# Moving the accumulator drain and its partial sums from ScalarE and GpSimd to VectorE, with a shorter closing sequence

A Trainium2 kernel in raw Bass, reviewed for correctness before it was run.

## The reference

~~~python
import numpy as np
import jax
import jax.numpy as jnp
def _softmax(x, axis=-1):
    return jax.nn.softmax(x, axis=axis)
def _gelu(x):
    return jax.nn.gelu(x, approximate=True)
def _silu(x):
    return jax.nn.silu(x)
def _sigmoid(x):
    return jax.nn.sigmoid(x)
def _layernorm(x, axis=-1, eps=1e-05):
    m = jnp.mean(x, axis=axis, keepdims=True)
    v = jnp.var(x, axis=axis, keepdims=True)
    return (x - m) / jnp.sqrt(v + eps)
def _scatter_add(tgt, idx, src, axis=0):
    return tgt.at[idx].add(src)
def _segment_sum(src, seg, n):
    return jax.ops.segment_sum(src, seg, n)
kernel_name = 'mk_adj_resnorm_d1_adj_r2_20b569'
def setup_inputs(seed: int=0):
    np.random.seed(seed)
    _w = jnp.asarray
    def _rec_inputs():
        import jax
        import jax.numpy as jnp
        _gk = jax.random.key(seed)
        x = 0.0002141 + 1 * jax.random.normal(jax.random.fold_in(_gk, 1), (8192, 128), jnp.float32)
        _a = jax.random.bernoulli(jax.random.fold_in(_gk, 2), 0.000976562, (8192, 8192))
        _a = jnp.logical_or(_a, jnp.swapaxes(_a, -1, -2))
        _a = jnp.logical_or(_a, jnp.eye(8192, dtype=bool))
        adj = _a.astype(jnp.int32)
        return (x, adj)
    x, adj = _rec_inputs()
    def _L0_gnn_setup():
        import jax, jax.numpy as jnp
        import numpy as np
        N, IN_DIM, OUT_DIM, K = (3072, 128, 32, 4)
        NEG_SLOPE = 0.2
        key = jax.random.key(seed)
        k1, k2, k3, k4 = jax.random.split(key, 4)
        h = jax.random.normal(k1, (N, IN_DIM), dtype=jnp.float32)
        adj = jax.random.randint(k2, (N, N), 0, 2, dtype=jnp.int32)
        W = jax.random.normal(k3, (OUT_DIM * K, IN_DIM), dtype=jnp.float32) * (1.414 / np.sqrt(IN_DIM))
        a = jax.random.normal(k4, (K, 2 * OUT_DIM), dtype=jnp.float32) * (1.414 / np.sqrt(OUT_DIM))
        return {'h': h, 'adj': adj, 'W': W, 'a': a}
    _L0_gnn_all = _L0_gnn_setup()
    _L0_gnn_in = {k: v for k, v in _L0_gnn_all.items() if k in ('W', 'a')}
    del _L0_gnn_all
    return {'x': x, 'adj': adj, 'L0_gnn_W': _L0_gnn_in['W'], 'L0_gnn_a': _L0_gnn_in['a']}
def reference(x, adj, L0_gnn_W, L0_gnn_a):
    import jax
    import jax.numpy as jnp
    def _L0_gnn_ref(h, adj, W, a):
        import jax, jax.numpy as jnp
        import numpy as np
        N, IN_DIM, OUT_DIM, K = (3072, 128, 32, 4)
        NEG_SLOPE = 0.2
        n = h.shape[0]
        Wh = (h @ W.T).reshape(n, K, OUT_DIM).transpose(1, 0, 2)
        a1 = a[:, :OUT_DIM]
        a2 = a[:, OUT_DIM:]
        score_src = jnp.einsum('knd,kd->kn', Wh, a1)[:, :, None]
        score_dst = jnp.einsum('knd,kd->kn', Wh, a2)[:, None, :]
        e = jax.nn.leaky_relu(score_src + score_dst, NEG_SLOPE)
        e = jnp.where((adj == 0)[None, :, :], -jnp.inf, e)
        alpha = jax.nn.softmax(e, axis=-1)
        alpha = jnp.nan_to_num(alpha, nan=0.0)
        h_prime = jnp.einsum('kij,kjd->kid', alpha, Wh)
        return h_prime.transpose(1, 0, 2).reshape(n, K * OUT_DIM)
    x = _layernorm(x + _L0_gnn_ref(x, adj, L0_gnn_W, L0_gnn_a), axis=-1)
    return x
_drawn_inputs = setup_inputs
def setup_inputs(seed=0):
    import zlib
    import numpy as np
    out = dict(_drawn_inputs(seed))
    spreads = {}
    factors = {}
    for name, (base, spread) in spreads.items():
        noise = np.random.default_rng([zlib.crc32(name.encode()), seed]).standard_normal(out[name].shape)
        drawn = base * np.exp(spread * noise) if base else spread * noise
        out[name] = jnp.asarray(drawn.astype(out[name].dtype))
    for name, factor in factors.items():
        out[name] = (out[name] * factor).astype(out[name].dtype)
    return out
~~~

## The kernel before

This version passed the check below.

~~~python
from contextlib import ExitStack
import concourse.bass as bass
from concourse import mybir
def gat_layernorm(nc, x, adj, W, a, out):
    fp32, bf16, fp16, i32 = mybir.dt.float32, mybir.dt.bfloat16, mybir.dt.float16, mybir.dt.int32
    u8, i8, fp8 = mybir.dt.uint8, mybir.dt.int8, mybir.dt.float8e4
    ALU = mybir.AluOpType
    ACT = mybir.ActivationFunctionType
    AX = mybir.AxisListType
    P = 128
    N, D_IN = x.shape
    HEADS, D_OUT = a.shape[0], a.shape[1] // 2
    D_ALL = HEADS * D_OUT
    SLOPE, EPS = 0.2, 1e-5
    STEEP = 2.0 ** 40
    EXPONENT_BITS = 0x7F800000
    TINY = 1e-37
    ONES = 0x01010101
    U, E = 2, 2
    IB = U * E
    ROWS = IB * P
    GROUPS = N // ROWS
    QUADS = N // ROWS
    JB = N // P
    XT = N // ROWS
    NA = 4
    N8 = 2
    NS = 4
    NL = 2
    WORDS = ROWS * IB // 4
    HC = D_OUT + 1
    BP, FP = 3, 2
    BC, FC = BP * HC, FP * HC
    CH = BC + FC
    CHUNKS = IB * HEADS
    PER_BANK = 512 // CH
    BANKS = -(-CHUNKS // PER_BANK)
    USED = PER_BANK * CH
    PC = D_ALL + 2 * HEADS
    TJ = 512 // (HEADS * HC)
    UNITS = -(-JB // TJ)
    NU = BANKS // 2
    NX = 4
    DVE_TILES = [(3, 3), (2, 3)]
    POOL_TILES = [(3, 2), (2, 2), (1, 2), (3, 1), (2, 1)]
    ACT_TILES = [(n, h) for n in range(IB) for h in range(HEADS) if (n, h) not in DVE_TILES + POOL_TILES]
    ctx = ExitStack()
    with ctx:
        def sb(name, shape, dt):
            return ctx.enter_context(nc.sbuf_tensor(name, shape, dt))
        def sem(name):
            return ctx.enter_context(nc.semaphore(name))
        G_words = sb("G", [P, JB, HEADS * BC], bf16)
        G = G_words[:, :, :].rearrange("p j (h s c) -> p j h s c", h=HEADS, s=BP)
        F = sb("F", [P, JB, HEADS, FP, HC], fp16)
        s_all = sb("s_all", [P, 2, HEADS, ROWS], fp32)
        adj_t = sb("adj_t", [P, NA, IB, ROWS], i32)
        edge = sb("edge", [P, N8, IB, ROWS], i8)
        step = sb("step", [P, NS, HEADS, WORDS], i32)
        rest = sb("rest", [P, NL, HEADS, WORDS], i32)
        xr = sb("xr", [P, 2, IB, D_IN], fp32)
        res, y = xr[:, 0], xr[:, 1]
        edge16 = edge[:, :, :, :].bitcast(bf16)
        step_u8, step_f8, rest_f8 = (
            t[:, :, :, :].bitcast(dt).rearrange("p n h (u i e) -> p n h u i e", u=U, e=E)
            for t, dt in ((step, u8), (step, fp8), (rest, fp8)))
        S_words = step[:, :, :, :].rearrange("p n h w -> p (n h w)").bitcast(fp32)
        w_sb, identf, proj = S_words[:, 0:D_IN], S_words[:, D_IN:D_IN + P], S_words[:, D_IN + P:D_IN + P + PC]
        a_blk = sb("a_blk", [P, 2 * HEADS], fp32)
        identb = sb("identb", [P, P], bf16)
        zeros = sb("zeros", [P, 2], bf16)
        a_col = sb("a_col", [P, 2], fp32)
        sd = sb("sd", [P, 2, JB, HEADS], fp32)
        d_steep, d_neg = sd[:, 0], sd[:, 1]
        x_sb = adj_t[:, :, :, :].rearrange("p n b r -> p (n b r)").bitcast(fp32).rearrange(
            "p (t b f) -> p t b f", t=XT, b=IB)
        Bv, Fv = (s_all[:, 1, h, 0:JB * HEADS].rearrange("p (j h) -> p j h", h=HEADS) for h in range(2))
        alpha = sb("alpha", [P, JB, HEADS], fp32)
        beta = sb("beta", [P, JB, HEADS], fp32)
        d_part = sb("d_part", [P, HEADS], fp32)
        d_max = sb("d_max", [P, HEADS], fp32)
        wh_part = sb("wh_part", [P, 2 * XT], fp32)
        wh_big = sb("wh_big", [P, 2], fp32)
        sigma = sb("sigma", [P, 2], fp32)
        late = sb("late", [P, CHUNKS * CH], fp32)
        xT = late[:, 0:NX * ROWS].rearrange("p (n r) -> p n r", n=NX)
        zs = late[:, 0:JB * HEADS].rearrange("p (j h) -> p j h", h=HEADS)
        left = late[:, JB * HEADS:JB * HEADS + NU * TJ * HEADS * HC].rearrange("p (n j h c) -> p n j h c", n=NU, h=HEADS, c=HC)
        s_rows = late[:, NX * ROWS:NX * ROWS + 2 * P].rearrange("p (n r) -> p n r", n=2)
        acc_sb = late[:, :].rearrange("p (k c) -> p k c", c=CH)
        rden = sb("rden", [P, IB, HEADS], fp32)
        stats = sb("stats", [P, IB, 6], fp32)
        mv = sb("mv", [P, IB, 2], fp32)
        rstd = sb("rstd", [P, IB], fp32)
        eps_t = sb("eps_t", [P, 1], fp32)
        shift = sb("shift", [P, IB], fp32)
        half_t = sb("half_t", [P, IB], fp32)
        Wh = G_words[:, :, :].bitcast(fp32)[:, :, 0:HEADS * HC].rearrange("p j (h c) -> p j h c", h=HEADS)
        bank = [ctx.enter_context(nc.psum_tensor(f"bank{n}", [P, 512], fp32)) for n in range(8)]
        acc, tr = bank[0:BANKS], bank[BANKS:8]
        wide_G, wide_F = ([acc[2 * n + k][:, 0:TJ * HEADS * HC].rearrange("p (j h c) -> p j h c", h=HEADS, c=HC)
                           for n in range(NU)] for k in range(2))
        edgeT16 = [t[:, :].bitcast(bf16).rearrange("p (u i) -> p u i", u=U) for t in tr]
        edgeT8 = [t[:, :].bitcast(i8).rearrange("p (u i e) -> p u i e", u=U, e=E) for t in tr]
        edgeT = [t[:, :].bitcast(i32).unsqueeze(1).to_broadcast([P, HEADS, WORDS]) for t in tr]
        sT = nc.dram_tensor("sT_scratch", [HEADS, N], fp32, kind="Internal").ap()
        x_v = x.rearrange("(t u p e) f -> t p u e f", u=U, p=P, e=E)
        o_v = out.rearrange("(t u p e) f -> t p u e f", u=U, p=P, e=E)
        adj_v = adj.rearrange("(g u p e) (q n) -> g q p u e n", u=U, p=P, e=E, n=ROWS)
        sT_v = sT.rearrange("h (t n) -> t h n", n=ROWS)
        sT_rows = sT.rearrange("h (n j p) -> n j h p", n=2, p=P)
        def blocks(t):
            return t.rearrange("p (u e) f -> p u e f", u=U)
        consts_set = sem("consts_set")
        w_loaded = sem("w_loaded")
        a_set = sem("a_set")
        x_loaded = [sem(f"x_loaded{n}") for n in range(XT)]
        xT_psum = sem("xT_psum")
        xT_copied = sem("xT_copied")
        wT_psum = sem("wT_psum")
        proj_set = sem("proj_set")
        wh_psum = sem("wh_psum")
        wh_copied = sem("wh_copied")
        sT_psum = sem("sT_psum")
        s_copied = sem("s_copied")
        s_stored = sem("s_stored")
        s_loaded = [sem(f"s_loaded{n}") for n in range(2)]
        d_part_set = sem("d_part_set")
        d_max_set = sem("d_max_set")
        args_set = sem("args_set")
        d_set = sem("d_set")
        exps_set = sem("exps_set")
        wide_set = sem("wide_set")
        G0_set = sem("G0_set")
        F0_set = sem("F0_set")
        left_set = sem("left_set")
        G1_set = sem("G1_set")
        G2_set = sem("G2_set")
        f_set = sem("f_set")
        adj_loaded = [sem(f"adj_loaded{n}") for n in range(NA)]
        edge_set = sem("edge_set")
        transposed = sem("transposed")
        act_compared = sem("act_compared")
        pool_compared = sem("pool_compared")
        dve_compared = sem("dve_compared")
        step_set = sem("step_set")
        rest_set = sem("rest_set")
        rest_done = sem("rest_done")
        acc_done = sem("acc_done")
        acc_act = sem("acc_act")
        res_loaded = sem("res_loaded")
        var_set = sem("var_set")
        low_set = sem("low_set")
        top_set = sem("top_set")
        rden_set = sem("rden_set")
        sum_set = sem("sum_set")
        rstd_set = sem("rstd_set")
        shift_set = sem("shift_set")
        y_set = sem("y_set")
        stored = sem("stored")
        dve_chain = sem("dve_chain")
        def chunks_of(b):
            return min(PER_BANK, CHUNKS - b * PER_BANK)
        def quad_no(g, q):
            return g * QUADS + q
        def unit(m):
            return slice(m * TJ, min(m * TJ + TJ, JB))
        def at(eng, n):
            return n if isinstance(n, int) else eng.snap(n)
        block = ctx.enter_context(nc.Block())
        LEAD = 4
        CLOSING = (2, 3, 4, 5, 6, 7, 9, 10)
        S_QUADS = (6, 8, 10, 12)
        SCALED = 15
        def done(n):
            return n + LEAD
        @block.sync
        def _(sync):
            sync.sem_inc(stored, 16 * LEAD)
            sync.dma_start(w_sb, W[:, :]).then_inc(w_loaded, 16)
            for side in range(2):
                sync.dma_start(a_col[:, side:side + 1], a[:, side * D_OUT:(side + 1) * D_OUT].rearrange("h (c o) -> h c o", o=1)
                               ).then_inc(w_loaded, 16)
            for t in range(XT):
                sync.dma_start(blocks(x_sb[:, t]), x_v[t]).then_inc(x_loaded[t], 16)
            def load_s(g, n, h):
                src = sT_v[g, h:h + 1].unsqueeze(0).to_broadcast([P, 1, ROWS])
                sync.dma_start(s_all[:, n, h:h + 1], src).then_inc(s_loaded[n], 16)
            def load_adj(g, q):
                k = quad_no(g, q)
                if k < NA:
                    sync.wait_ge(xT_psum, (k + 1) * XT // NA)
                else:
                    sync.wait_ge(edge_set, k - NA + 1)
                for u in range(U):
                    sync.dma_start(adj_t[:, q % NA, u * E:(u + 1) * E], adj_v[g, q, :, u]).then_inc(adj_loaded[q % NA], 16)
            def store_rows(g):
                sync.wait_ge(y_set, done(g + 1))
                sync.dma_start(o_v[g], blocks(y)).then_inc(stored, 16)
            def load_rows(g):
                sync.dma_start(blocks(res), x_v[g]).then_inc(res_loaded, 16)
            for g in range(GROUPS):
                for q in range(QUADS):
                    load_adj(g, q)
                    if g == 0 and q + 1 == NA:
                        for n in range(2):
                            sync.wait_ge(s_copied, n + 1)
                            sync.dma_start(sT_rows[n], s_rows[:, n]).then_inc(s_stored, 16)
                        sync.wait_ge(s_stored, 32)
                        for h in range(HEADS):
                            load_s(0, 0, h)
                    if q == 4 and g > 0:
                        if g > 1:
                            store_rows(g - 2)
                        load_rows(g - 1)
                    if q in S_QUADS and g + 1 < GROUPS:
                        if g == 0:
                            sync.wait_ge(wide_set, UNITS)
                        else:
                            sync.wait_ge(rest_done, quad_no(g, 0))
                        load_s(g + 1, (g + 1) % 2, S_QUADS.index(q))
            store_rows(GROUPS - 2)
            load_rows(GROUPS - 1)
            store_rows(GROUPS - 1)
            sync.wait_ge(stored, 16 * done(GROUPS))
        @block.gpsimd
        def _(pool):
            nc.gpsimd.memset(a_blk[:, :], 0.0)
            nc.gpsimd.memset(zeros[:, :], 0.0)
            nc.gpsimd.memset(eps_t[:, :], EPS)
            nc.gpsimd.memset(half_t[:, :], -0.5)
            nc.gpsimd.memset(Wh[:, :, :, D_OUT], 1.0)
            nc.gpsimd.memset(identb[:, :], 0.0)
            nc.gpsimd.memset(identf, 0.0).then_inc(consts_set, 1)
            pool.wait_ge(consts_set, 1)
            nc.gpsimd.affine_select(out=identb[:, :], in_=identb[:, :], compare_op=ALU.not_equal, fill=1.0,
                                    base=0, pattern=[[-1, P]], channel_multiplier=1).then_inc(consts_set, 1)
            nc.gpsimd.affine_select(out=identf, in_=identf, compare_op=ALU.not_equal, fill=1.0,
                                    base=0, pattern=[[-1, P]], channel_multiplier=1).then_inc(consts_set, 1)
            def take_edges(k):
                pool.wait_ge(adj_loaded[k % NA], 16 * U * (k // NA + 1))
                if k >= N8:
                    pool.wait_ge(transposed, k - N8 + 1)
                nc.gpsimd.tensor_scalar(edge[:, k % N8], adj_t[:, k % NA], 1.0, -1.0, ALU.min, ALU.max).then_inc(edge_set, 1)
            def close(g, part):
                top, low = acc_sb[:, :, 0:HC], acc_sb[:, :, BC:BC + HC]
                def per_row(v, width):
                    return v.rearrange("p b h -> p (b h)").unsqueeze(2).to_broadcast([P, CHUNKS, width])
                rows = slice(g * IB, (g + 1) * IB)
                if part == 0:
                    pool.wait_ge(acc_act, done((g + 2) * BANKS))
                    nc.gpsimd.tensor_tensor(low, low, acc_sb[:, :, BC + HC:CH], ALU.add).then_inc(low_set, 1)
                elif part == 1:
                    nc.gpsimd.tensor_tensor(top, top, acc_sb[:, :, HC:2 * HC], ALU.add).then_inc(top_set, 1)
                elif part == 2:
                    pool.wait_ge(low_set, 2 * g + 1)
                    nc.gpsimd.tensor_tensor(low, low, per_row(beta[:, rows, :], HC), ALU.mult).then_inc(low_set, 1)
                elif part == 3:
                    pool.wait_ge(top_set, 4 * g + 1)
                    nc.gpsimd.tensor_tensor(top, top, acc_sb[:, :, 2 * HC:BC], ALU.add).then_inc(top_set, 1)
                elif part == 4:
                    pool.wait_ge(top_set, 4 * g + 2)
                    nc.gpsimd.tensor_tensor(top, top, per_row(alpha[:, rows, :], HC), ALU.mult).then_inc(top_set, 1)
                elif part == 5:
                    pool.wait_ge(top_set, 4 * g + 3)
                    pool.wait_ge(low_set, 2 * g + 2)
                    nc.gpsimd.tensor_tensor(top, top, low, ALU.add).then_inc(top_set, 1)
                elif part == 6:
                    pool.wait_ge(rden_set, g + 1)
                    pool.wait_ge(stored, 16 * done(g))
                    nc.gpsimd.tensor_tensor(y.rearrange("p b (h c) -> p (b h) c", h=HEADS), top[:, :, 0:D_OUT],
                                            per_row(rden[:, :, :], D_OUT), ALU.mult).then_inc(sum_set, 1)
                else:
                    pool.wait_ge(sum_set, 2 * g + 1)
                    pool.wait_ge(res_loaded, 16 * g + 16)
                    nc.gpsimd.tensor_tensor(y, y, res, ALU.add).then_inc(sum_set, 1)
            def inverse_deviation(g):
                pool.wait_ge(var_set, done(g + 1))
                nc.gpsimd.tensor_tensor(rstd[:, :], mv[:, :, 1], half_t[:, :], ALU.pow).then_inc(rstd_set, 1)
            for k in range(N8):
                take_edges(k)
            pool.wait_ge(d_part_set, 1)
            nc.gpsimd.partition_all_reduce(d_max[:, :], d_part[:, :], P, bass.bass_isa.ReduceOp.max).then_inc(d_max_set, 1)
            pool.wait_ge(d_part_set, 2)
            nc.gpsimd.partition_all_reduce(wh_big[:, 1:2], wh_big[:, 0:1], P, bass.bass_isa.ReduceOp.max).then_inc(d_max_set, 1)
            for m in range(UNITS):
                pool.wait_ge(G1_set, m + 1)
                blk = unit(m)
                nc.gpsimd.tensor_tensor(G[:, blk, :, 2, :], left[:, m % NU, 0:blk.stop - blk.start], G[:, blk, :, 1, :],
                                        ALU.subtract).then_inc(G2_set, 1)
            pool.wait_ge(d_set, 1)
            for g in range(GROUPS):
                if POOL_TILES:
                    pool.wait_ge(s_loaded[g % 2], 16 * HEADS * (g // 2 + 1))
                for q in range(QUADS):
                    k = quad_no(g, q)
                    if POOL_TILES:
                        if k >= NS:
                            pool.wait_ge(rest_done, k - NS + 1)
                        for n, h in POOL_TILES:
                            last = nc.gpsimd.tensor_scalar(step_u8[:, k % NS, h, n // E, :, n % E], s_all[:, g % 2, h],
                                                           STEEP, d_steep[:, q * IB + n, h:h + 1], ALU.mult, ALU.add)
                        last.then_inc(pool_compared, 1)
                    if k + N8 < GROUPS * QUADS:
                        take_edges(k + N8)
                    if q in CLOSING and g > 0:
                        close(g - 1, CLOSING.index(q))
                    if q == 13 and g > 0:
                        inverse_deviation(g - 1)
            for part in range(len(CLOSING)):
                close(GROUPS - 1, part)
            inverse_deviation(GROUPS - 1)
        @block.scalar
        def _(act):
            act.sem_inc(acc_act, BANKS + LEAD)
            act.sem_inc(y_set, LEAD)
            act.wait_ge(consts_set, 1)
            nc.scalar.activation(sigma[:, 0:1], eps_t[:, :], ACT.Exp)
            def copy_x(t):
                act.wait_ge(xT_psum, t + 1)
                if t >= NX:
                    act.wait_ge(wh_psum, t - NX + 1)
                nc.scalar.copy(xT[:, t % NX], tr[t % 2][:, :]).then_inc(xT_copied, 1)
            for t in range(XT):
                copy_x(t)
                if t == 1:
                    act.wait_ge(wT_psum, 1)
                    nc.scalar.copy(proj, acc[BANKS - 1][:, 0:PC]).then_inc(proj_set, 1)
            act.wait_ge(args_set, 1)
            nc.scalar.activation(Fv[:, :, :], Bv[:, :, :], ACT.Exp, scale=SLOPE).then_inc(exps_set, 1)
            act.wait_ge(exps_set, 1)
            nc.scalar.activation(Bv[:, :, :], Bv[:, :, :], ACT.Exp).then_inc(exps_set, 1)
            for n in range(2):
                act.wait_ge(sT_psum, n + 1)
                nc.scalar.copy(s_rows[:, n], tr[n][:, 0:P]).then_inc(s_copied, 1)
            act.wait_ge(args_set, 2)
            nc.scalar.activation(alpha[:, :, :], alpha[:, :, :], ACT.Exp)
            nc.scalar.activation(beta[:, :, :], beta[:, :, :], ACT.Exp).then_inc(exps_set, 1)
            def second_part(m):
                act.wait_ge(left_set, m + 1)
                blk = unit(m)
                nc.scalar.copy(G[:, blk, :, 1, :], left[:, m % NU, 0:blk.stop - blk.start]).then_inc(G1_set, 1)
            for m in range(UNITS):
                act.wait_ge(wide_set, m + 1)
                blk = unit(m)
                n = blk.stop - blk.start
                nc.scalar.copy(G[:, blk, :, 0, :], wide_G[m % NU][:, 0:n]).then_inc(G0_set, 1)
                nc.scalar.copy(F[:, blk, :, 0, :], wide_F[m % NU][:, 0:n]).then_inc(F0_set, 1)
                if m > 0:
                    second_part(m - 1)
            second_part(UNITS - 1)
            def take_sums(g):
                act.wait_ge(var_set, done(g))
                for b in range(BANKS):
                    n_ch = chunks_of(b)
                    act.wait_ge(acc_done, at(act, g * BANKS + b + 1))
                    nc.scalar.copy(late[:, b * USED:b * USED + n_ch * CH], acc[b][:, 0:n_ch * CH]).then_inc(acc_act, 1)
            def normalise(g):
                act.wait_ge(shift_set, g + 1)
                for b in range(IB):
                    last = nc.scalar.activation(y[:, b], y[:, b], ACT.Identity, scale=rstd[:, b:b + 1],
                                                bias=shift[:, b:b + 1])
                last.then_inc(y_set, 1)
            def group(g, n, first=False):
                act.wait_ge(s_loaded[n], 8 * HEADS * (g + 2 - n))
                for q in range(QUADS):
                    if not first or q >= NS:
                        act.wait_ge(rest_done, at(act, quad_no(g, q) - NS + 1))
                    for b, h in ACT_TILES:
                        last = nc.scalar.activation(step_u8[:, q % NS, h, b // E, :, b % E], s_all[:, n, h], ACT.Sigmoid,
                                                    scale=STEEP, bias=d_steep[:, q * IB + b, h:h + 1])
                    last.then_inc(act_compared, 1)
                    if q == 1 and not first:
                        take_sums(g - 1)
                    if q == SCALED and not first:
                        normalise(g - 1)
            act.wait_ge(d_set, 1)
            group(0, 0, first=True)
            with act.Fori(0, GROUPS // 2 - 1) as u:
                g = 2 * u + 1
                group(g, 1)
                group(g + 1, 0)
            group(GROUPS - 1, 1)
            take_sums(GROUPS - 1)
            normalise(GROUPS - 1)
        @block.vector
        def _(dve):
            links = [0]
            def link(ins):
                links[0] += 1
                ins.then_inc(dve_chain, 1)
                return links[0]
            dve.sem_inc(var_set, LEAD)
            dve.wait_ge(consts_set, 1)
            dve.wait_ge(w_loaded, 48)
            for h in range(HEADS):
                rows = slice(h * D_OUT, (h + 1) * D_OUT)
                last = nc.vector.tensor_copy(a_blk[rows, :].rearrange("p (s h) -> p s h", s=2)[:, :, h], a_col[rows, :])
            last.then_inc(a_set, 1)
            for t in range(XT):
                dve.wait_ge(wh_psum, t + 1)
                for half in range(2):
                    src = acc[2 * (t % NU) + half][:, 0:2 * PC].rearrange("p (b c) -> p b c", b=2)
                    nc.vector.tensor_copy(Wh[:, t * IB + 2 * half:t * IB + 2 * half + 2, :, 0:D_OUT],
                                          src[:, :, 0:D_ALL].rearrange("p b (h c) -> p b h c", h=HEADS))
                    nc.vector.tensor_reduce(wh_part[:, 2 * t + half:2 * t + half + 1], src[:, :, 0:D_ALL], AX.XY,
                                            ALU.max, apply_absolute_value=True)
                    last = nc.vector.tensor_copy(sd[:, :, t * IB + 2 * half:t * IB + 2 * half + 2, :],
                                                 src[:, :, D_ALL:PC].rearrange("p b (s h) -> p s b h", s=2))
                last.then_inc(wh_copied, 1)
            dve.wait_ge(wh_copied, XT)
            s_c, d_c = sd[:, 0], sd[:, 1]
            dve.wait_ge(dve_chain, link(nc.vector.tensor_reduce(wh_big[:, 0:1], wh_part[:, :], AX.X, ALU.max)))
            nc.vector.tensor_reduce(d_part[:, :], d_c.rearrange("p j h -> p h j"), AX.X, ALU.max).then_inc(d_part_set, 1)
            nc.vector.tensor_scalar(wh_big[:, 0:1], wh_big[:, 0:1], 1.0, None, ALU.max).then_inc(d_part_set, 1)
            dve.wait_ge(d_max_set, 1)
            D_b = d_max[:, :].unsqueeze(1).to_broadcast([P, JB, HEADS])
            nc.vector.tensor_tensor(Bv[:, :, :], d_c, D_b, ALU.subtract).then_inc(args_set, 1)
            dve.wait_ge(dve_chain, link(nc.vector.tensor_tensor(alpha[:, :, :], s_c, D_b, ALU.add)))
            dve.wait_ge(dve_chain, link(nc.vector.scalar_tensor_tensor(
                beta[:, :, :], alpha[:, :, :], SLOPE, alpha[:, :, :], ALU.mult, ALU.max)))
            dve.wait_ge(dve_chain, link(nc.vector.tensor_tensor(zs, alpha[:, :, :], beta[:, :, :], ALU.subtract)))
            nc.vector.scalar_tensor_tensor(beta[:, :, :], alpha[:, :, :], SLOPE, beta[:, :, :], ALU.mult, ALU.subtract)
            dve.wait_ge(d_max_set, 2)
            dve.wait_ge(dve_chain, link(nc.vector.tensor_scalar(
                sigma[:, 0:1].bitcast(i32), wh_big[:, 1:2].bitcast(i32), EXPONENT_BITS, None, ALU.bitwise_and)))
            nc.vector.tensor_copy(alpha[:, :, :], zs).then_inc(args_set, 1)
            dve.wait_ge(dve_chain, link(nc.vector.tensor_scalar(sigma[:, 1:2], sigma[:, 0:1], 2.0 ** -14, None, ALU.mult)))
            dve.wait_ge(dve_chain, link(nc.vector.reciprocal(sigma[:, 0:1], sigma[:, 1:2])))
            dve.wait_ge(exps_set, 1)
            dve.wait_ge(dve_chain, link(nc.vector.tensor_scalar(Fv[:, :, :], Fv[:, :, :], sigma[:, 0:1], None, ALU.mult)))
            dve.wait_ge(exps_set, 2)
            def weigh(m):
                blk = unit(m)
                n = blk.stop - blk.start
                for v, to, freed in ((Bv, wide_G, G0_set), (Fv, wide_F, F0_set)):
                    if m >= NU:
                        dve.wait_ge(freed, m - NU + 1)
                        dve.wait_ge(left_set if freed is G0_set else f_set, m - NU + 1)
                    last = nc.vector.tensor_tensor(to[m % NU][:, 0:n], Wh[:, blk],
                                                   v[:, blk, :].unsqueeze(3).to_broadcast([P, n, HEADS, HC]), ALU.mult)
                last.then_inc(wide_set, 1)
            def leave(m):
                blk = unit(m)
                n = blk.stop - blk.start
                dve.wait_ge(G0_set, m + 1)
                if m >= NU:
                    dve.wait_ge(G2_set, m - NU + 1)
                nc.vector.tensor_tensor(left[:, m % NU, 0:n], wide_G[m % NU][:, 0:n], G[:, blk, :, 0, :],
                                        ALU.subtract).then_inc(left_set, 1)
                dve.wait_ge(F0_set, m + 1)
                nc.vector.tensor_tensor(F[:, blk, :, 1, :], wide_F[m % NU][:, 0:n], F[:, blk, :, 0, :],
                                        ALU.subtract).then_inc(f_set, 1)
            for m in range(UNITS):
                weigh(m)
                if m > 0:
                    leave(m - 1)
                if m == 1:
                    dve.wait_ge(sT_psum, 2)
                    dve.wait_ge(dve_chain, link(nc.vector.tensor_scalar(d_steep, d_neg, STEEP, None, ALU.mult)))
                    nc.vector.tensor_scalar(d_neg, d_neg, -1.0, None, ALU.mult).then_inc(d_set, 1)
                if m == 2:
                    dve.wait_ge(exps_set, 3)
                    nc.vector.tensor_scalar(beta[:, :, :], beta[:, :, :], sigma[:, 1:2], None, ALU.mult)
            leave(UNITS - 1)
            def compare(g, q, n):
                if q == 0:
                    dve.wait_ge(s_loaded[n], 8 * HEADS * (g + 2 - n))
                dve.wait_ge(transposed, at(dve, quad_no(g, q) + 1))
                for b, h in DVE_TILES:
                    last = nc.vector.scalar_tensor_tensor(step_u8[:, q % NS, h, b // E, :, b % E], s_all[:, n, h],
                                                          d_neg[:, q * IB + b, h:h + 1], edgeT8[q % 2][:, b // E, :, b % E],
                                                          ALU.is_ge, ALU.logical_and)
                last.then_inc(dve_compared, 1)
            def take_step(g, q):
                nth = at(dve, quad_no(g, q) + 1)
                dve.wait_ge(dve_compared, nth)
                dve.wait_ge(act_compared, nth)
                dve.wait_ge(pool_compared, nth)
                for part in ((slice(HEADS - 1, HEADS), slice(0, WORDS // U)), (slice(0, HEADS - 1), slice(0, WORDS))):
                    last = nc.vector.scalar_tensor_tensor(step[:, q % NS, part[0], part[1]], edgeT[q % 2][:, part[0], part[1]],
                                                          ONES, step[:, q % NS, part[0], part[1]],
                                                          ALU.bitwise_and, ALU.bitwise_and)
                last.then_inc(step_set, 1)
            def take_rest(g, q, waits=True):
                nth = at(dve, quad_no(g, q) + 1)
                dve.wait_ge(step_set, nth)
                if waits:
                    dve.wait_ge(rest_done, at(dve, quad_no(g, q) - NL + 1))
                nc.vector.scalar_tensor_tensor(rest[:, q % NL], step[:, q % NS], ONES, edgeT[q % 2],
                                               ALU.bitwise_xor, ALU.bitwise_and).then_inc(rest_set, 1)
            CHAIN0, CHAIN_STEP = links[0], 3
            def finish(g):
                got = [0]
                def then(ins):
                    got[0] += 1
                    ins.then_inc(dve_chain, 1)
                def wait_last():
                    dve.wait_ge(dve_chain, CHAIN0 + g * CHAIN_STEP + got[0])
                top = acc_sb[:, :, 0:HC]
                dve.wait_ge(top_set, 4 * g + 4)
                then(nc.vector.tensor_scalar(rden[:, :, :], top[:, :, D_OUT].rearrange("p (b h) -> p b h", h=HEADS),
                                             TINY, None, ALU.max))
                wait_last()
                nc.vector.reciprocal(rden[:, :, :], rden[:, :, :]).then_inc(rden_set, 1)
                for _ in range(3):
                    yield
                dve.wait_ge(sum_set, 2 * g + 2)
                for b in range(IB):
                    last = nc.vector.bn_stats(stats[:, b], y[:, b])
                then(last)
                wait_last()
                yield
                for b in range(IB):
                    last = nc.vector.bn_aggr(mv[:, b], stats[:, b])
                last.then_inc(dve_chain, 1)
                got[0] += 1
                wait_last()
                nc.vector.tensor_scalar(mv[:, :, 1], mv[:, :, 1], EPS, None, ALU.add).then_inc(var_set, 1)
                assert got[0] == CHAIN_STEP
                for _ in range(1):
                    yield
                dve.wait_ge(rstd_set, g + 1)
                nc.vector.scalar_tensor_tensor(shift[:, :], mv[:, :, 0], -1.0, rstd[:, :], ALU.mult, ALU.mult
                                               ).then_inc(shift_set, 1)
            def group(g, n, first=False, last=False):
                closing = iter(()) if first else finish(g - 1)
                for q in range(QUADS):
                    take_step(g, q)
                    if q + 1 < QUADS:
                        compare(g, q + 1, n)
                    elif not last:
                        compare(g + 1, 0, 1 - n)
                    take_rest(g, q, waits=not first or q >= NL)
                    if q >= 8:
                        next(closing, None)
                for _ in closing:
                    pass
            compare(0, 0, 0)
            group(0, 0, first=True)
            with dve.Fori(0, GROUPS // 2 - 1) as u:
                g = 2 * u + 1
                group(g, 1)
                group(g + 1, 0)
            group(GROUPS - 1, 1, last=True)
            for _ in finish(GROUPS - 1):
                pass
        @block.tensor
        def _(pe):
            pe.wait_ge(consts_set, 3)
            def transpose_x(t):
                pe.wait_ge(x_loaded[t], 16)
                if t > 1:
                    pe.wait_ge(xT_copied, t - 1)
                for b in range(IB):
                    last = nc.tensor.transpose(tr[t % 2][:, b * P:(b + 1) * P], x_sb[:, t, b], identf)
                last.then_inc(xT_psum, 1)
            def project(t):
                pe.wait_ge(xT_copied, t + 1)
                if t >= NU:
                    pe.wait_ge(wh_copied, t - NU + 1)
                for b in range(IB):
                    last = nc.tensor.matmul(acc[2 * (t % NU) + b // 2][:, (b % 2) * PC:(b % 2 + 1) * PC],
                                            xT[:, t % NX, b * P:(b + 1) * P], proj, start=True, stop=True)
                last.then_inc(wh_psum, 1)
            transpose_x(0)
            transpose_x(1)
            pe.wait_ge(a_set, 1)
            pe.wait_ge(w_loaded, 48)
            nc.tensor.transpose(acc[BANKS - 1][:, 0:P], w_sb, identf)
            nc.tensor.matmul(acc[BANKS - 1][:, P:PC], w_sb, a_blk[:, :], start=True, stop=True).then_inc(wT_psum, 1)
            pe.wait_ge(proj_set, 1)
            for t in range(XT):
                project(t)
                if t + 2 < XT:
                    transpose_x(t + 2)
            pe.wait_ge(wh_copied, XT)
            pe.wait_ge(xT_copied, XT)
            for n in range(2):
                nc.tensor.transpose(tr[n][:, 0:P], sd[:, 0, n * JB // 2:(n + 1) * JB // 2, :].rearrange("p j h -> p (j h)"), identf
                                    ).then_inc(sT_psum, 1)
            def transpose_edges(q):
                for u in range(U):
                    for b in range(IB):
                        last = nc.tensor.transpose(edgeT16[q % 2][:, u, b * P:(b + 1) * P],
                                                   edge16[:, q % N8, b, u * P:(u + 1) * P], identb[:, :])
                last.then_inc(transposed, 1)
            def add_quad(q, matrix, values, width, first, before=None, after=None):
                for k in range(BANKS):
                    if before is not None:
                        before(k)
                    for c in range(k * PER_BANK, k * PER_BANK + chunks_of(k)):
                        b, h = c // HEADS, c % HEADS
                        col = c % PER_BANK * CH + first
                        for n in range(IB):
                            last = nc.tensor.matmul(acc[k][:, col:col + width],
                                                    matrix[:, h, n // E, b * P:(b + 1) * P, n % E],
                                                    values[:, q * IB + n, h].rearrange("p s c -> p (s c)"),
                                                    start=False, stop=False, skip_group_check=True)
                    if after is not None:
                        after(k)
                return last
            def open_bank(g, k):
                pe.wait_ge(acc_act, done(g * BANKS + k + 1))
                nc.tensor.matmul(acc[k][:, USED:USED + 2], identb[:, :], zeros[:, :], start=True, stop=False,
                                 skip_group_check=True)
            def close_bank(k):
                nc.tensor.matmul(acc[k][:, USED:USED + 2], identb[:, :], zeros[:, :], start=False, stop=True,
                                 skip_group_check=True).then_inc(acc_done, 1)
            def group(g):
                for q in range(QUADS):
                    k = quad_no(g, q)
                    pe.wait_ge(step_set, k + 1)
                    add_quad(q, step_f8[:, q % NS], G, BC, 0, before=(lambda b: open_bank(g, b)) if q == 0 else None)
                    pe.wait_ge(rest_set, k + 1)
                    if k + 2 < GROUPS * QUADS:
                        pe.wait_ge(edge_set, k + 3)
                        transpose_edges(q + 2)
                    add_quad(q, rest_f8[:, q % NL], F, FC, BC, after=close_bank if q + 1 == QUADS else None
                             ).then_inc(rest_done, 1)
            pe.wait_ge(s_copied, 2)
            for k in range(2):
                pe.wait_ge(edge_set, k + 1)
                transpose_edges(k)
            pe.wait_ge(G2_set, UNITS)
            pe.wait_ge(f_set, UNITS)
            for g in range(GROUPS):
                group(g)
_INS = ["x", "adj", "L0_gnn_W", "L0_gnn_a"]
def kernel(**inputs):
    import numpy as np
    import concourse.bacc as bacc
    from concourse.bass_utils import run_bass_kernel_spmd
    nc = bacc.Bacc("TRN2", target_bir_lowering=False, num_devices=1)
    arrays, args = {}, []
    for name in _INS:
        v = np.ascontiguousarray(inputs[name])
        arrays[f"in_{name}"] = v
        args.append(nc.dram_tensor(f"in_{name}", v.shape, mybir.dt.from_np(v.dtype), kind="ExternalInput").ap())
    shape = inputs["x"].shape
    args.append(nc.dram_tensor("out", shape, mybir.dt.float32, kind="ExternalOutput").ap())
    gat_layernorm(nc, *args)
    r = run_bass_kernel_spmd(nc, [arrays], core_ids=[0])
    return r.results[0]["out"]
~~~

## The change

The six accumulator banks were copied whole to SBUF by ScalarE, and GpSimd then added the three bf16 parts and two fp16 parts. VectorE now adds the parts while draining each bank, into compact `top_sums` and `low_sums` tiles. ScalarE is left with the comparisons and the normalisation. GpSimd's closing sequence falls from eight parts to five, and its slots in the quad loop are moved earlier.

~~~diff
--- before.py
+++ after.py
@@ -86,9 +86,9 @@
         xT = late[:, 0:NX * ROWS].rearrange("p (n r) -> p n r", n=NX)
         zs = late[:, 0:JB * HEADS].rearrange("p (j h) -> p j h", h=HEADS)
         left = late[:, JB * HEADS:JB * HEADS + NU * TJ * HEADS * HC].rearrange("p (n j h c) -> p n j h c", n=NU, h=HEADS, c=HC)
         s_rows = late[:, NX * ROWS:NX * ROWS + 2 * P].rearrange("p (n r) -> p n r", n=2)
-        acc_sb = late[:, :].rearrange("p (k c) -> p k c", c=CH)
+        top_sums, low_sums = (late[:, n * CHUNKS * HC:(n + 1) * CHUNKS * HC].rearrange("p (k c) -> p k c", c=HC) for n in range(2))
         rden = sb("rden", [P, IB, HEADS], fp32)
         stats = sb("stats", [P, IB, 6], fp32)
         mv = sb("mv", [P, IB, 2], fp32)
         rstd = sb("rstd", [P, IB], fp32)
@@ -146,9 +146,10 @@
         step_set = sem("step_set")
         rest_set = sem("rest_set")
         rest_done = sem("rest_done")
         acc_done = sem("acc_done")
-        acc_act = sem("acc_act")
+        acc_taken = sem("acc_taken")
+        top_part = sem("top_part")
         res_loaded = sem("res_loaded")
         var_set = sem("var_set")
         low_set = sem("low_set")
         top_set = sem("top_set")
@@ -168,9 +169,9 @@
         def at(eng, n):
             return n if isinstance(n, int) else eng.snap(n)
         block = ctx.enter_context(nc.Block())
         LEAD = 4
-        CLOSING = (2, 3, 4, 5, 6, 7, 9, 10)
+        CLOSING = (2, 3, 4, 6, 7)
         S_QUADS = (6, 8, 10, 12)
         SCALED = 15
         def done(n):
             return n + LEAD
@@ -242,31 +243,22 @@
                 if k >= N8:
                     pool.wait_ge(transposed, k - N8 + 1)
                 nc.gpsimd.tensor_scalar(edge[:, k % N8], adj_t[:, k % NA], 1.0, -1.0, ALU.min, ALU.max).then_inc(edge_set, 1)
             def close(g, part):
-                top, low = acc_sb[:, :, 0:HC], acc_sb[:, :, BC:BC + HC]
+                top, low = top_sums, low_sums
                 def per_row(v, width):
                     return v.rearrange("p b h -> p (b h)").unsqueeze(2).to_broadcast([P, CHUNKS, width])
                 rows = slice(g * IB, (g + 1) * IB)
                 if part == 0:
-                    pool.wait_ge(acc_act, done((g + 2) * BANKS))
-                    nc.gpsimd.tensor_tensor(low, low, acc_sb[:, :, BC + HC:CH], ALU.add).then_inc(low_set, 1)
+                    pool.wait_ge(acc_taken, done((g + 2) * BANKS))
+                    nc.gpsimd.tensor_tensor(low, low, per_row(beta[:, rows, :], HC), ALU.mult).then_inc(low_set, 1)
                 elif part == 1:
-                    nc.gpsimd.tensor_tensor(top, top, acc_sb[:, :, HC:2 * HC], ALU.add).then_inc(top_set, 1)
+                    nc.gpsimd.tensor_tensor(top, top, per_row(alpha[:, rows, :], HC), ALU.mult).then_inc(top_set, 1)
                 elif part == 2:
-                    pool.wait_ge(low_set, 2 * g + 1)
-                    nc.gpsimd.tensor_tensor(low, low, per_row(beta[:, rows, :], HC), ALU.mult).then_inc(low_set, 1)
+                    pool.wait_ge(top_set, 2 * g + 1)
+                    pool.wait_ge(low_set, g + 1)
+                    nc.gpsimd.tensor_tensor(top, top, low, ALU.add).then_inc(top_set, 1)
                 elif part == 3:
-                    pool.wait_ge(top_set, 4 * g + 1)
-                    nc.gpsimd.tensor_tensor(top, top, acc_sb[:, :, 2 * HC:BC], ALU.add).then_inc(top_set, 1)
-                elif part == 4:
-                    pool.wait_ge(top_set, 4 * g + 2)
-                    nc.gpsimd.tensor_tensor(top, top, per_row(alpha[:, rows, :], HC), ALU.mult).then_inc(top_set, 1)
-                elif part == 5:
-                    pool.wait_ge(top_set, 4 * g + 3)
-                    pool.wait_ge(low_set, 2 * g + 2)
-                    nc.gpsimd.tensor_tensor(top, top, low, ALU.add).then_inc(top_set, 1)
-                elif part == 6:
                     pool.wait_ge(rden_set, g + 1)
                     pool.wait_ge(stored, 16 * done(g))
                     nc.gpsimd.tensor_tensor(y.rearrange("p b (h c) -> p (b h) c", h=HEADS), top[:, :, 0:D_OUT],
                                             per_row(rden[:, :, :], D_OUT), ALU.mult).then_inc(sum_set, 1)
@@ -311,9 +303,8 @@
                 close(GROUPS - 1, part)
             inverse_deviation(GROUPS - 1)
         @block.scalar
         def _(act):
-            act.sem_inc(acc_act, BANKS + LEAD)
             act.sem_inc(y_set, LEAD)
             act.wait_ge(consts_set, 1)
             nc.scalar.activation(sigma[:, 0:1], eps_t[:, :], ACT.Exp)
             def copy_x(t):
@@ -348,14 +339,8 @@
                 nc.scalar.copy(F[:, blk, :, 0, :], wide_F[m % NU][:, 0:n]).then_inc(F0_set, 1)
                 if m > 0:
                     second_part(m - 1)
             second_part(UNITS - 1)
-            def take_sums(g):
-                act.wait_ge(var_set, done(g))
-                for b in range(BANKS):
-                    n_ch = chunks_of(b)
-                    act.wait_ge(acc_done, at(act, g * BANKS + b + 1))
-                    nc.scalar.copy(late[:, b * USED:b * USED + n_ch * CH], acc[b][:, 0:n_ch * CH]).then_inc(acc_act, 1)
             def normalise(g):
                 act.wait_ge(shift_set, g + 1)
                 for b in range(IB):
                     last = nc.scalar.activation(y[:, b], y[:, b], ACT.Identity, scale=rstd[:, b:b + 1],
@@ -369,10 +354,8 @@
                     for b, h in ACT_TILES:
                         last = nc.scalar.activation(step_u8[:, q % NS, h, b // E, :, b % E], s_all[:, n, h], ACT.Sigmoid,
                                                     scale=STEEP, bias=d_steep[:, q * IB + b, h:h + 1])
                     last.then_inc(act_compared, 1)
-                    if q == 1 and not first:
-                        take_sums(g - 1)
                     if q == SCALED and not first:
                         normalise(g - 1)
             act.wait_ge(d_set, 1)
             group(0, 0, first=True)
@@ -380,9 +363,8 @@
                 g = 2 * u + 1
                 group(g, 1)
                 group(g + 1, 0)
             group(GROUPS - 1, 1)
-            take_sums(GROUPS - 1)
             normalise(GROUPS - 1)
         @block.vector
         def _(dve):
             links = [0]
@@ -390,8 +372,9 @@
                 links[0] += 1
                 ins.then_inc(dve_chain, 1)
                 return links[0]
             dve.sem_inc(var_set, LEAD)
+            dve.sem_inc(acc_taken, BANKS + LEAD)
             dve.wait_ge(consts_set, 1)
             dve.wait_ge(w_loaded, 48)
             for h in range(HEADS):
                 rows = slice(h * D_OUT, (h + 1) * D_OUT)
@@ -488,19 +471,28 @@
                 if waits:
                     dve.wait_ge(rest_done, at(dve, quad_no(g, q) - NL + 1))
                 nc.vector.scalar_tensor_tensor(rest[:, q % NL], step[:, q % NS], ONES, edgeT[q % 2],
                                                ALU.bitwise_xor, ALU.bitwise_and).then_inc(rest_set, 1)
+            def take_sums(g):
+                for b in range(BANKS):
+                    n_ch = chunks_of(b)
+                    sums = acc[b][:, 0:n_ch * CH].rearrange("p (k c) -> p k c", c=CH)
+                    top, low = (t[:, b * PER_BANK:b * PER_BANK + n_ch] for t in (top_sums, low_sums))
+                    dve.wait_ge(acc_done, at(dve, g * BANKS + b + 1))
+                    nc.vector.tensor_tensor(top, sums[:, :, 0:HC], sums[:, :, HC:2 * HC], ALU.add).then_inc(top_part, 1)
+                    nc.vector.tensor_tensor(low, sums[:, :, BC:BC + HC], sums[:, :, BC + HC:CH], ALU.add)
+                    dve.wait_ge(top_part, at(dve, g * BANKS + b + 1))
+                    nc.vector.tensor_tensor(top, top, sums[:, :, 2 * HC:BC], ALU.add).then_inc(acc_taken, 1)
             CHAIN0, CHAIN_STEP = links[0], 3
             def finish(g):
                 got = [0]
                 def then(ins):
                     got[0] += 1
                     ins.then_inc(dve_chain, 1)
                 def wait_last():
                     dve.wait_ge(dve_chain, CHAIN0 + g * CHAIN_STEP + got[0])
-                top = acc_sb[:, :, 0:HC]
-                dve.wait_ge(top_set, 4 * g + 4)
-                then(nc.vector.tensor_scalar(rden[:, :, :], top[:, :, D_OUT].rearrange("p (b h) -> p b h", h=HEADS),
+                dve.wait_ge(top_set, 2 * g + 2)
+                then(nc.vector.tensor_scalar(rden[:, :, :], top_sums[:, :, D_OUT].rearrange("p (b h) -> p b h", h=HEADS),
                                              TINY, None, ALU.max))
                 wait_last()
                 nc.vector.reciprocal(rden[:, :, :], rden[:, :, :]).then_inc(rden_set, 1)
                 for _ in range(3):
@@ -526,8 +518,10 @@
             def group(g, n, first=False, last=False):
                 closing = iter(()) if first else finish(g - 1)
                 for q in range(QUADS):
                     take_step(g, q)
+                    if q == 0 and not first:
+                        take_sums(g - 1)
                     if q + 1 < QUADS:
                         compare(g, q + 1, n)
                     elif not last:
                         compare(g + 1, 0, 1 - n)
@@ -542,8 +536,9 @@
                 g = 2 * u + 1
                 group(g, 1)
                 group(g + 1, 0)
             group(GROUPS - 1, 1, last=True)
+            take_sums(GROUPS - 1)
             for _ in finish(GROUPS - 1):
                 pass
         @block.tensor
         def _(pe):
@@ -600,9 +595,9 @@
                     if after is not None:
                         after(k)
                 return last
             def open_bank(g, k):
-                pe.wait_ge(acc_act, done(g * BANKS + k + 1))
+                pe.wait_ge(acc_taken, done(g * BANKS + k + 1))
                 nc.tensor.matmul(acc[k][:, USED:USED + 2], identb[:, :], zeros[:, :], start=True, stop=False,
                                  skip_group_check=True)
             def close_bank(k):
                 nc.tensor.matmul(acc[k][:, USED:USED + 2], identb[:, :], zeros[:, :], start=False, stop=True,
~~~

## The check

The check is the build for the chip, then a run in the instruction-level simulator with its race detector on. The run must end, and the outputs must be finite and agree with the reference within bounds. The ways it can end:

A. it passes
B. a data race: two accesses to the same memory (SBUF, PSUM or DRAM) that nothing orders, a PSUM bank conflict among them
C. a semaphore race: a wait that different increments can meet, or an increment or clear that is not ordered with a wait and can change what the wait sees
D. deadlock or hang: instructions wait on each other for ever, whether the build finds the cycle, the simulator stops, or the run times out
E. NaN or inf turns up in an output or on the way
F. wrong values: finite, but they differ from the reference by more than the check allows
G. a read of memory that was never written or still holds another tile's data, or an access out of bounds
H. the build refuses the kernel: no space, an operand or instruction that the hardware rules do not allow, or a check of the builder such as low-precision accumulation
I. the chip stops the program with an error

## The review, before the run

**PSUM operands of the new drain (least trusted).** `take_sums` issues `nc.vector.tensor_tensor(top, sums[:, :, 0:HC], sums[:, :, HC:2 * HC], ALU.add)`. `sums` is a view of `acc[b]`, so both tensor inputs are in PSUM. The `low` add on `sums[:, :, BC:BC + HC]` and `sums[:, :, BC + HC:CH]` has the same form.

The Trainium skill's page "PSUM — Partial Sum Buffer" allows a VectorE instruction one tensor input from PSUM; the chip reads a second one as zeros. Every older VectorE instruction here keeps to one: `leave` pairs `wide_G` with `G`, `take_step` pairs `edgeT` with `step`, and `compare` pairs `edgeT8` with `s_all`. Only the third new add (`top, top, sums[...]`) is legal. A build that checks operands stops here. Otherwise parts two and five would be lost on the chip.

**Schedule of the closing parts.** `CLOSING = (2, 3, 4, 6, 7)` puts part 3 at GpSimd's q = 6, where it executes `pool.wait_ge(rden_set, g + 1)`.
- `rden_set` comes from the first step of `finish`, which VectorE runs inside a group only under `if q >= 8: next(closing, None)`. That line is unchanged.
- In group 1, GpSimd has raised `pool_compared` to 16 + 7 = 23 when it blocks at q = 6.
- VectorE's `take_step(1, 7)` needs `pool_compared` >= 24, so it never reaches q = 8.
- Neither engine can move. Before the change the wait was at q = 9, after GpSimd's comparisons for q = 8, so it was satisfiable.

If the build accepts the kernel, the run hangs in group 1 and no output is compared.

**Semaphore counts.**
- `acc_taken` starts at BANKS + LEAD = 10. `open_bank(0, 5)` needs 10, `open_bank(1, 0)` needs 11, and `close(0, 0)` needs 16 = 10 + 6. Safe.
- `top_part` rises six per group and each wait is for `g * BANKS + b + 1`. It counts 96 over 16 groups. Safe.
- `top_set` now gains two per group (waits 2g+1 and 2g+2) and `low_set` one (wait g+1). These agree.
- `var_set`, `sum_set`, `rstd_set` and `shift_set` keep their counts.

**Bank ownership.** VectorE waits for `acc_done` on bank b, which follows that bank's last matmul. TensorE reopens the bank only after the third add raises `acc_taken`. Both earlier reads precede that add on VectorE. Edge transposes use banks 6 and 7. Safe.

**Reuse of `late`.**
- `top_sums` is columns 0:528 and `low_sums` is 528:1056. Both overlap `left` (256:1444) and `xT`. TensorE waits for `G2_set` and `f_set` before any accumulation, and `acc_done` carries that order to VectorE.
- `s_rows` starts at 2048 and is not touched.
- Dropping ScalarE's `var_set` wait is sound. VectorE runs all of `finish(g - 1)` before `take_sums(g)`, and that waits for `sum_set`, so GpSimd has finished reading the previous tiles.

**Read after write.** The third add waits for `top_part` before reading `top`. GpSimd waits for the sixth `acc_taken` before scaling. `alpha` and `beta` are finished before VectorE's first drain, so GpSimd sees them through `acc_taken`.

**Shapes and numerics.** HC = 33, CH = 165, three chunks per bank, one in the last. Slices `b * PER_BANK` to `+ n_ch` cover all 16 chunks, so nothing unwritten is read. The sums stay fp32.

**Other cycles.** `take_sums(g - 1)` at q = 0 needs only TensorE's previous group, whose `take_rest` came earlier. No cycle there.

Two faults remain. The operand fault can be seen at build time; the wait cycle needs a run. No line shown proves that the build tests the operand rule, which keeps the hang close behind.

Chances: A 1%, B 1%, C 1%, D 42%, E 0.5%, F 2%, G 0.5%, H 51%, I 1%.

Forecast: H

## The result

The version was refused by the build.

~~~text
AssertionError: tensor_tensor: in0 and in1 cannot both be in PSUM; an instruction reads at most one non-scalar input from PSUM (copy one to SBUF first)
  line 368, in gat_layernorm: @block.vector
  line 537, in _: group(g, 1)
  line 523, in group: take_sums(g - 1)
  line 481, in take_sums: nc.vector.tensor_tensor(top, sums[:, :, 0:HC], sums[:, :, HC:2 * HC], ALU.add).then_inc(top_part, 1)
~~~

## The repair

A later version passed the same check. Against the failing version:

~~~diff
--- before.py
+++ after.py
@@ -148,7 +148,6 @@
         rest_done = sem("rest_done")
         acc_done = sem("acc_done")
         acc_taken = sem("acc_taken")
-        top_part = sem("top_part")
         res_loaded = sem("res_loaded")
         var_set = sem("var_set")
         low_set = sem("low_set")
@@ -170,7 +169,7 @@
             return n if isinstance(n, int) else eng.snap(n)
         block = ctx.enter_context(nc.Block())
         LEAD = 4
-        CLOSING = (2, 3, 4, 6, 7)
+        CLOSING = (2, 3, 4, 9, 10)
         S_QUADS = (6, 8, 10, 12)
         SCALED = 15
         def done(n):
@@ -478,10 +477,9 @@
                     sums = acc[b][:, 0:n_ch * CH].rearrange("p (k c) -> p k c", c=CH)
                     top, low = (t[:, b * PER_BANK:b * PER_BANK + n_ch] for t in (top_sums, low_sums))
                     dve.wait_ge(acc_done, at(dve, g * BANKS + b + 1))
-                    nc.vector.tensor_tensor(top, sums[:, :, 0:HC], sums[:, :, HC:2 * HC], ALU.add).then_inc(top_part, 1)
-                    nc.vector.tensor_tensor(low, sums[:, :, BC:BC + HC], sums[:, :, BC + HC:CH], ALU.add)
-                    dve.wait_ge(top_part, at(dve, g * BANKS + b + 1))
-                    nc.vector.tensor_tensor(top, top, sums[:, :, 2 * HC:BC], ALU.add).then_inc(acc_taken, 1)
+                    for to, part in ((top, sums[:, :, 0:BC]), (low, sums[:, :, BC:CH])):
+                        last = nc.vector.tensor_reduce(to, part.rearrange("p k (s c) -> p k c s", c=HC), AX.X, ALU.add)
+                    last.then_inc(acc_taken, 1)
             CHAIN0, CHAIN_STEP = links[0], 3
             def finish(g):
                 got = [0]
~~~

## Which parts matter

Each of these was run through the same check:

- only the part of the repair at lines 173 to 173 (from `CLOSING = (2, 3, 4, 6, 7)`) of the failing version: was refused by the build, as before
- only the part of the repair at lines 481 to 484 (from `nc.vector.tensor_tensor(top, sums[:, :, 0:HC], sums[:, :, HC:2 * HC], `) of the failing version: deadlocked ("DeadlockException: Deadlock detected! / simulate(): machine quiescent with 51 timeline(s) still parked — deadlock: /   core 0 I-1299: parked on SemWait { wait: SyncWait { sync_type: semaphore, id: 161, ant_name: Some("rden_set"), wait_mode: sem_ge_imm, wait_value: Some(1), wait_reg: None }, receive_overhead_ns: 8 }")
- the repair without its part at lines 151 to 151 (from `top_part = sem("top_part")`) of the failing version: passed the check
- the repair without its part at lines 173 to 173 (from `CLOSING = (2, 3, 4, 6, 7)`) of the failing version: deadlocked ("DeadlockException: Deadlock detected! / simulate(): machine quiescent with 51 timeline(s) still parked — deadlock: /   core 0 I-1299: parked on SemWait { wait: SyncWait { sync_type: semaphore, id: 160, ant_name: Some("rden_set"), wait_mode: sem_ge_imm, wait_value: Some(1), wait_reg: None }, receive_overhead_ns: 8 }")

## Why

**The fault.** VectorE's new `take_sums` slices one PSUM bank twice and adds the slices: `nc.vector.tensor_tensor(top, sums[:, :, 0:HC], sums[:, :, HC:2 * HC], ALU.add)`. `sums` is a view of `acc[b]`, and `acc` is made of `psum_tensor` banks, so in0 and in1 are both in PSUM. The builder allows one non-scalar PSUM input per instruction and asserts.

The traceback fits the order in which the code is built. Group 0 is built with `first=True`, which skips `take_sums`. The first call comes from `group(g, 1)` in the `Fori` body, at q = 0, and line 481 is the first add in it. The next line, the `low` add of `sums[:, :, BC:BC + HC]` and `sums[:, :, BC + HC:CH]`, breaks the same rule, but the build never reached it. The third add reads `top` from SBUF and one PSUM slice, so it is legal.

**A second fault behind it.** `CLOSING = (2, 3, 4, 6, 7)` puts part 3 of the closing sequence in GpSimd's q = 6. With QUADS = 16, take group 1, where GpSimd calls `close(0, 3)`.

- The waiter: at q = 6 GpSimd does its comparisons, which bring `pool_compared` to 16 + 7 = 23. It then takes edges and stops at `pool.wait_ge(rden_set, g + 1)` with g = 0, a wait for 1. Its q = 7 and q = 8 comparisons come after this wait in code order.
- The holder: VectorE raises `rden_set` in the first step of `finish(0)`, reached only through `if q >= 8: next(closing, None)`. Before that come `take_step(1, 7)`, which needs `pool_compared` of 24, and `take_step(1, 8)`, which needs 25.

GpSimd therefore waits for VectorE's q = 8, and VectorE waits at q = 7 for GpSimd's next comparisons.

**What the runs decide.**

- The `CLOSING` line repaired alone: refused by the build as before.
- Lines 481 to 484 repaired alone: the build passes and the simulator deadlocks, parked on `rden_set` with wait value 1, which is the wait above.
- The repair without its `CLOSING` line: the same deadlock.
- The repair without its `top_part` line: passes.

So lines 481 to 484 remove the reported failure, and the `CLOSING` line is also needed to pass. Deleting `top_part = sem("top_part")` is tidying.

**Why the repair cures.** Each `tensor_reduce` takes one PSUM input. The view `p k (s c) -> p k c s` puts the part index innermost, so `AX.X` sums three parts into `top` and two into `low`. That is the arithmetic of the three adds without a second PSUM operand. `top` is no longer read back, so the wait on `top_part` goes too. `acc_taken` now rides on the second reduce, still once per bank.

`CLOSING = (2, 3, 4, 9, 10)` returns the two late parts to the quads they had before the change. At q = 9 GpSimd has raised `pool_compared` to 16 + 10 = 26 before it waits, enough for VectorE to pass q = 8.

**Not settled.** The printed runs do not show whether q = 8 would serve for part 3 (not run). Nor do they show whether copying one slice to SBUF and keeping the adds, as the message suggests, would pass (not run).

## On a chip

Yes: the Trainium skill's PSUM page states that VectorE reads a second PSUM tensor input as zeros and reports no error, so the second bf16 part and the second fp16 part would drop out of the sums silently. The `CLOSING` wait cycle would also stop a chip before any output could be compared; this rests on the semaphore order in the code and on the simulator's deadlock, not on a chip run.

## The review in hindsight

The forecast was H and it was right for the right reason. The deciding step was to ask where both operands live: "`sums` is a view of `acc[b]`, so both tensor inputs are in PSUM". Comparing with `leave`, `take_step` and `compare`, each with one PSUM input, supported it.

The review also found the latent hang and placed it correctly: GpSimd blocked at q = 6 with `pool_compared` at 23, VectorE needing 24 at q = 7. The run with only lines 481 to 484 repaired deadlocked on `rden_set`, as the review said it would if "the build accepts the kernel".

It put the build refusal first but gave D 42%, because "No line shown proves that the build tests the operand rule". That was a fair limit on what the code could show. No step of the argument was contradicted by the runs.

## What to carry to other kernels

When a PSUM drain moves to VectorE and is fused with arithmetic, trace every tensor operand back to its allocation: one instruction may take at most one tensor input from PSUM. A sum over parts of one bank can be a `tensor_reduce` over a rearranged view, which has a single input. When parts of a schedule move earlier, find the code position of each semaphore's producer and check that it does not itself need something the waiting engine issues later. A build error can hide such a deadlock, so fixing the reported line may not be enough.
